# Causal rotary attention plus a two-layer local-attention transformer, added to input

A Trainium2 kernel in raw Bass, and a series of changes to it. Each change is traced through the code, then its result is given.

Each turn handles two sequences of 256 tokens as four tiles of 128 tokens. `X` is normalized for both branches; one applies rotary factors and runs 16-head causal attention, the other runs two layers of 8-head attention over a 64-token window with token shift and a gated feed-forward, and `final` sums both with the input and bias. Every engine but sync walks its own stream derived from one `SCHEDULE`, in which the steps of each attention group are spread by lags. PE fills seven PSUM buffers; for each of them an `emptied` semaphore counts drains, and for each but `out`, whose groups `s_pv` counts, a `filled` semaphore counts fills; gpsimd adds one to each `emptied` at the start, and `take`, `full` and `taken` turn the use order of a turn into thresholds. Further semaphores order the SBUF buffers, sync loads `X` and the weights by DMA, and scalar stores `OUT` by DMA.

## The inputs

The reference program's inputs, by name, type and shape:

~~~text
L0_attn_input: float32 [16, 256, 128]
L0_attn_Wq: float32 [128, 128]
L0_attn_Wk: float32 [128, 128]
L0_attn_Wv: float32 [128, 128]
L0_attn_Wo: float32 [128, 128]
L0_attn_bo: float32 [128]
L0_ffn_wqkv: float32 [2, 128, 1536]
L0_ffn_q_scale: float32 [2, 64]
L0_ffn_k_scale: float32 [2, 64]
L0_ffn_wo: float32 [2, 512, 128]
L0_ffn_ln_g: float32 [2, 128]
L0_ffn_ln_b: float32 [2, 128]
L0_ffn_w1: float32 [2, 128, 682]
L0_ffn_b1: float32 [2, 682]
L0_ffn_w2: float32 [2, 341, 128]
L0_ffn_b2: float32 [2, 128]
~~~

## The kernel

This version passes the check below.

~~~python
from contextlib import ExitStack
import numpy as np
import concourse.bass as bass
from concourse import mybir
ALU = mybir.AluOpType
ACT = mybir.ActivationFunctionType
AX_X = mybir.AxisListType.X
F32 = mybir.dt.float32
BF16 = mybir.dt.bfloat16
P = 128
T = 256
PAIR = 2
TILES = PAIR * T // P
N = PAIR * T
HA, DA = 16, 8
HB, DB = 8, 64
WIN = 64
DEPTH = 2
INNER = HB * DB
CH = INNER // P
HID = 341
HC = [(0, 128), (128, 128), (256, 85)]
NEG = -1.0e30
EPS = 1e-5
LN2 = float(np.log(2.0))
def causal_position(pos):
    return 4 * (pos % 4) + pos // 4
def shape_constants():
    f = np.float32
    t = np.arange(T, dtype=f)
    theta = np.repeat(f(10000.0) ** (-np.arange(0, P, 2, dtype=f) / f(P)), 2).astype(f)
    ang = (t[:, None] * theta[None, :]).astype(f)
    cos_a, sin_a = np.cos(ang), np.sin(ang)
    sin_a[:, 0::2] *= -1
    half = np.arange(0, DB, 2, dtype=f)
    inv = (f(1.0) / f(10000.0) ** (half / f(DB))).astype(f)
    fr = (t[:, None] * inv[None, :]).astype(f)
    fr = np.concatenate([fr, fr], -1)
    base = ((half + f(0.4 * DB)) / f(1.4 * DB)).astype(f)
    sc = base[None, :] ** ((t - T // 2) / f(WIN // 2))[:, None].astype(f)
    sc = np.concatenate([sc, sc], -1).astype(f)
    sign = np.ones(DB, f)
    sign[:DB // 2] = -1
    cos_b = np.stack([np.cos(fr) * sc * 8, np.cos(fr) / sc], 1)
    sin_b = np.stack([np.sin(fr) * sign * sc * 8, np.sin(fr) * sign / sc], 1)
    halves = lambda a: a.reshape(2, P, -1).transpose(1, 0, 2).reshape(P, -1)
    row = np.arange(P)
    head = np.stack([(row // DA == causal_position(p)) / np.sqrt(DA) for p in range(HA)], 1)
    q, k = row[:, None], row[None, :]
    causal = np.where(k <= q, 0, NEG)
    open_ = np.zeros((P, P))
    first = np.where((k <= q) & (k >= q - WIN), 0, NEG)
    k2 = np.arange(WIN, T)[None, :]
    second = np.where((k2 <= q + P) & (k2 >= q + P - WIN), 0, NEG)
    parts = [
        ("ident", np.eye(P)), ("cos_a", halves(cos_a)), ("sin_a", halves(sin_a)),
        ("cos_b", halves(cos_b)), ("sin_b", halves(sin_b)), ("head", head),
        ("mask_a0", np.tile(causal, (1, 4))), ("mask_a1", np.tile(np.concatenate([open_, causal], 1), (1, 2))),
        ("mask_b0", np.tile(first, (1, 4))), ("mask_b1", np.tile(second, (1, 2))),
    ]
    at, n = {}, 0
    for name, a in parts:
        at[name] = (n, n + a.shape[1])
        n += a.shape[1]
    return at, np.ascontiguousarray(np.concatenate([a for _, a in parts], 1).astype(f))
def attention_groups():
    a, b = [], []
    for t in range(TILES):
        heads = 4 if t % 2 == 0 else 2
        for p in range(0, HA, heads):
            a.append(("a", t, p, heads, P * (1 + t % 2), 0))
        for p in range(0, HB, heads):
            b.append(("b", t, p, heads, P if t % 2 == 0 else T - WIN, 0 if t % 2 == 0 else WIN))
    return a, b
A_GROUPS, B_GROUPS = attention_groups()
GROUPS = []
def _schedule():
    out = []
    left = list(A_GROUPS)
    def att(g, layer):
        GROUPS.append((*g, layer))
        out.append(("att", len(GROUPS) - 1))
    def causal(n):
        for _ in range(n):
            if left:
                att(left.pop(0), 0)
    out += [("norm", 0), ("turn_x", 0), ("qkv_a", 0)]
    for layer in range(DEPTH):
        for t in range(TILES):
            out.append(("qkv_b", (layer, t)))
            if t >= 1:
                out.append(("turn_qk", (layer, t - 1)))
            causal(1)
        out.append(("turn_qk", (layer, TILES - 1)))
        for g in B_GROUPS:
            att(g, layer)
        out.append(("drain", 0))
        out.append(("wo", layer))
        causal(2)
        out.append(("mean", layer))
        causal(1)
        out.append(("var", layer))
        causal(2)
        for c in range(len(HC)):
            out.append(("up", (layer, c)))
            causal(1)
        out.append(("down", layer))
        if layer == DEPTH - 1:
            causal(len(left))
            out.append(("drain", 0))
    out.append(("final", 0))
    return out
SCHEDULE = _schedule()
NG = len(GROUPS)
def with_lags(**lags):
    out, last, done = [], -1, {name: 0 for name in lags}
    for item in SCHEDULE:
        if item[0] == "att":
            last = item[1]
            for name, lag in lags.items():
                while done[name] <= last - lag:
                    out.append((name, done[name]))
                    done[name] += 1
        elif item[0] == "drain":
            for name in lags:
                while done[name] <= last:
                    out.append((name, done[name]))
                    done[name] += 1
        else:
            out.append(item)
    return out
PE_ORDER = with_lags(scores=0, turn_p=2, values=3)
def tile_key(k):
    return ("out", GROUPS[k][0], GROUPS[k][6], GROUPS[k][1])
def _tile_groups():
    found = {}
    for k in range(NG):
        found.setdefault(tile_key(k), []).append(k)
    return found
TILE_GROUPS = _tile_groups()
def _bank_turns():
    turn, count = {}, {}
    def use(bank, key):
        turn[key] = (bank, count.get(bank, 0))
        count[bank] = count.get(bank, 0) + 1
    ring = 0
    for name, a in PE_ORDER:
        if name == "scores":
            use(f"scores{a % 2}", ("scores", a))
        elif name == "turn_p":
            use(f"turned{ring % 2}", ("turn_p", a))
            ring += 1
        elif name == "values":
            if TILE_GROUPS[tile_key(a)][0] == a:
                use("out_" + GROUPS[a][0], tile_key(a))
        elif name in ("turn_x", "turn_qk"):
            for part in range(2):
                use(f"turned{ring % 2}", (name, a, part))
                ring += 1
        elif name in ("qkv_a", "qkv_b"):
            use("pair", (name, a))
            use("single", (name + "_v", a))
        elif name == "up":
            use("pair", (name, a))
        elif name in ("wo", "mean", "var", "down", "final"):
            use("single", (name, a))
    return turn, count
TURN, USES = _bank_turns()
def program(nc, x, wq, wk, wv, wo_a, bo, wqkv, qs, ks, wo, lg, lb, w1, b1, w2, b2, consts, out):
    at, _ = shape_constants()
    turns = x.shape[0] // PAIR
    with ExitStack() as ctx:
        def sb(name, shape, dt=F32):
            return ctx.enter_context(nc.sbuf_tensor(name, shape, dt))
        def sem(name):
            return ctx.enter_context(nc.semaphore(name))
        CONST = sb("CONST", [P, consts.shape[1]])
        def table(name):
            return CONST[:, at[name][0]:at[name][1]]
        MASKS = sb("MASKS", [P, at["mask_b1"][1] - at["mask_a0"][0]], BF16)
        def mask(name):
            return MASKS[:, at[name][0] - at["mask_a0"][0]:at[name][1] - at["mask_a0"][0]]
        IDENT = table("ident")
        IDENT_B = sb("IDENT_B", [P, P], BF16)
        MEAN = sb("MEAN", [P, P])
        WA = sb("WA", [P, 4, P])
        WAT = sb("WAT", [P, 4, P])
        WQKV = sb("WQKV", [P, DEPTH, 3 * INNER])
        WO = sb("WO", [P, DEPTH, CH, P])
        W1 = sb("W1", [P, DEPTH, 2 * HID])
        W2 = sb("W2", [P, DEPTH, len(HC), P])
        B1 = sb("B1", [P, DEPTH, 2, len(HC)])
        COLS = sb("COLS", [P, 3, DEPTH])
        BO = sb("BO", [P, P])
        QKS = sb("QKS", [P, DEPTH, 2, DB])
        COS_B = sb("COS_B", [P, DEPTH, 2, 2, DB])
        SIN_B = sb("SIN_B", [P, DEPTH, 2, 2, DB])
        EPSC = sb("EPSC", [P, 1])
        LNB = sb("LNB", [P, 1])
        X = sb("X", [P, TILES, P])
        XR = sb("XR", [P, N])
        XN = sb("XN", [P, TILES, P])
        ROT1 = sb("ROT1", [P, TILES, P])
        ROT2 = sb("ROT2", [P, TILES, P])
        RX = sb("RX", [P, TILES, P])
        STATS = sb("STATS", [P, TILES, 6])
        WAITED = sb("WAITED", [P, 1])
        MV = sb("MV", [P, TILES, 2])
        LNV = sb("LNV", [P, TILES])
        RSTD = sb("RSTD", [P, TILES])
        XT = [sb(f"XT{n}", [P, N]) for n in range(3)]
        H = sb("H", [P, PAIR, T + 1])
        RXT = sb("RXT", [P, N])
        QA = sb("QA", [P, N])
        KA = sb("KA", [P, N])
        KMA = sb("KMA", [P, HA, N])
        VA = sb("VA", [P, TILES, HA * 32])
        OA = sb("OA", [P, N])
        SQ = sb("SQ", [P, 2 * INNER])
        NN = sb("NN", [P, 4, 2 * HB])
        AN = sb("AN", [P, 2 * INNER])
        T1 = sb("T1", [P, 2 * INNER])
        T2 = sb("T2", [P, 2 * INNER])
        QKR = sb("QKR", [P, 2 * INNER])
        QB = sb("QB", [P, CH, N])
        KMB = sb("KMB", [P, CH, 2, N])
        VB = sb("VB", [P, TILES, INNER])
        OB = sb("OB", [P, CH, N])
        PROB = [sb(f"PROB{n}", [P, 512]) for n in range(2)]
        PROB_L = [sb(f"PROB_L{n}", [P, 2, T]) for n in range(2)]
        PT = [sb(f"PT{n}", [P, 512]) for n in range(2)]
        NMAX = sb("NMAX", [P, 2, 4])
        SUM = sb("SUM", [P, 2, 4])
        RSUM = sb("RSUM", [P, 2, 4])
        HCEN = ROT1[:, :, :].rearrange("p t e -> p (t e)")
        HSQ = ROT2[:, :, :].rearrange("p t e -> p (t e)")
        HLN = RXT
        HRS = KA
        HN = RX[:, :, :].rearrange("p t e -> p (t e)")
        HG = sb("HG", [P, N])
        GEL = sb("GEL", [P, N])
        HIDT = sb("HIDT", [P, len(HC), N])
        OUT = sb("OUT", [P, TILES, P])
        bank = {name: ctx.enter_context(nc.psum_tensor("ps_" + name, [P, w], F32)) for name, w in
                (("scores0", 512), ("scores1", 512), ("turned0", 512), ("turned1", 512), ("pair", 1024),
                 ("single", 512), ("out", 512))}
        bank["out_a"] = bank["out"]
        bank["out_b"] = bank["out"]
        names = ("scores0", "scores1", "turned0", "turned1", "pair", "single", "out")
        filled = {n: sem("filled_" + n) for n in names}
        emptied = {n: sem("emptied_" + n) for n in names}
        s_load, s_weights, s_store = sem("x_loaded"), sem("weights_loaded"), sem("out_stored")
        s_ones, s_masks, s_wat, s_wturn = sem("constants_ready"), sem("masks_ready"), sem("wat_ready"), sem("w_turned")
        s_tab = sem("tables_ready")
        s_mv, s_lnv, s_rstd, s_xn = sem("mv_ready"), sem("lnv_ready"), sem("rstd_ready"), sem("xn_ready")
        s_stats = sem("stats_ready")
        s_rot, s_rx, s_xr = sem("rot_ready"), sem("rx_ready"), sem("xr_ready")
        s_h, s_rxt = sem("h_ready"), sem("rxt_ready")
        s_qa, s_kma, s_va = sem("qa_ready"), sem("kma_ready"), sem("va_ready")
        s_sq, s_n2r, s_n2, s_ln, s_rn, s_an = (sem(n) for n in ("sq_ready", "n2_raw", "n2_ready", "n2_ln", "rn_ready", "an_ready"))
        s_t1, s_t2, s_qkr = sem("t1_ready"), sem("t2_ready"), sem("qkr_ready")
        s_qb, s_kmb, s_vb = sem("qb_ready"), sem("kmb_ready"), sem("vb_ready")
        s_max, s_exp, s_rs, s_prob, s_pt, s_pv = (sem(n) for n in ("max_ready", "exp_ready", "rsum_ready", "prob_ready", "pt_ready", "pt_used"))
        s_tp = sem("prob_used")
        s_oa, s_ob = sem("oa_ready"), sem("ob_ready")
        s_x1, s_h2, s_cen, s_hsq, s_hln, s_hrs, s_hn, s_hg = (sem(n) for n in (
            "x1_ready", "h2_ready", "centred", "hsq_ready", "hln_ready", "hrs_ready", "hn_ready", "hg_ready"))
        s_gel, s_hid, s_x2, s_out = sem("gelu_ready"), sem("hidden_ready"), sem("x2_ready"), sem("out_ready")
        block = ctx.enter_context(nc.Block())
        x_view = x.rearrange("(i b) (h p) e -> i p (b h) e", b=PAIR, p=P)
        out_view = out.rearrange("(i b) (h p) e -> i p (b h) e", b=PAIR, p=P)
        WEIGHT_LOADS = [0]
        def bank_name(key):
            b = TURN[key][0]
            return "out" if b.startswith("out") else b
        order, per = {}, {n: 0 for n in names}
        for key, (b, _) in TURN.items():
            n = bank_name(key)
            order[key] = per[n]
            per[n] += 1
        def take(e, i, key):
            n = bank_name(key)
            e.wait_ge(emptied[n], i * per[n] + order[key] + 1)
            return bank[n]
        def full(e, i, key):
            n = bank_name(key)
            e.wait_ge(filled[n], i * per[n] + order[key] + 1)
            return bank[n]
        def taken(e, i, key):
            n = bank_name(key)
            e.wait_ge(emptied[n], i * per[n] + order[key] + 2)
        def turn_before(e, i):
            e.wait_ge(emptied["single"], i * per["single"] + 1)
        def tile_tokens(t):
            return slice(t * P, (t + 1) * P)
        def probs(k):
            kind, t, p0, heads, keys, k0, layer = GROUPS[k]
            if kind == "b" and t % 2 == 1:
                return PROB_L[k % 2][:, :, k0:k0 + keys]
            return PROB[k % 2][:, 0:heads * keys].rearrange("p (h k) -> p h k", h=heads)
        def prob_block(k, h, kb):
            kind, t, p0, heads, keys, k0, layer = GROUPS[k]
            if kind == "b" and t % 2 == 1:
                return PROB_L[k % 2][:, h, kb * P:(kb + 1) * P]
            return PROB[k % 2][:, h * keys + kb * P:h * keys + (kb + 1) * P]
        def evac_engine(k):
            return "act" if k % 4 == 0 else "dve"
        def evac(e, i, k):
            b = full(e, i, ("turn_p", k))
            if k >= 2:
                e.wait_ge(s_pv, i * NG + k - 1)
            kind, t, p0, heads, keys, k0, layer = GROUPS[k]
            done = emptied[bank_name(("turn_p", k))]
            if e.engine == mybir.EngineType.Activation:
                e.activation(PT[k % 2][:, :], b[:, :], ACT.Copy).then_inc(done, 1)
            else:
                e.tensor_copy(PT[k % 2][:, :], b[:, :]).then_inc(done, 1)
        @block.sync
        def _(sp):
            def load(dst, src):
                sp.dma_start(dst, src).then_inc(s_weights, 16)
                WEIGHT_LOADS[0] += 1
            sp.dma_start(CONST[:, :], consts).then_inc(s_weights, 16)
            WEIGHT_LOADS[0] += 1
            for n, w in enumerate((wq, wk, wv, wo_a)):
                load(WA[:, n, :], w)
            load(BO[:, :], bo.rearrange("(a n) -> a n", a=1).to_broadcast([P, P]))
            for layer in range(DEPTH):
                load(QKS[:, layer, 0, :], qs[layer:layer + 1, :].to_broadcast([P, DB]))
                load(QKS[:, layer, 1, :], ks[layer:layer + 1, :].to_broadcast([P, DB]))
                load(WQKV[:, layer, :], wqkv[layer])
                load(WO[:, layer, :, :], wo[layer].rearrange("(c p) n -> p c n", p=P))
                load(W1[:, layer, :], w1[layer])
                for c, (a, m) in enumerate(HC):
                    load(W2[0:m, layer, c, :], w2[layer, a:a + m, :])
                    for g in range(2):
                        load(B1[0:m, layer, g, c:c + 1], b1[layer, g * HID + a:g * HID + a + m].rearrange("(p a) -> p a", a=1))
                for n, v in enumerate((lg, lb, b2)):
                    load(COLS[:, n, layer:layer + 1], v[layer].rearrange("(p a) -> p a", a=1))
            sp.dma_start(X[:, :, :], x_view[0]).then_inc(s_load, 16)
            with sp.Fori(1, turns) as i:
                sp.wait_ge(s_xn, i * TILES)
                sp.wait_ge(s_xr, i)
                sp.dma_start(X[:, :, :], x_view[i]).then_inc(s_load, 16)
        NW = WEIGHT_LOADS
        @block.gpsimd
        def _(pool):
            for n in names:
                pool.sem_inc(emptied[n], 1)
            pool.sem_inc(s_store, 1)
            pool.memset(MEAN[:, :], 1.0 / P).then_inc(s_ones, 1)
            pool.memset(EPSC[:, :], EPS).then_inc(s_ones, 1)
            pool.memset(LNB[:, :], 10 * LN2).then_inc(s_ones, 1)
            pool.memset(H[:, :, :], 0.0).then_inc(s_ones, 1)
            pool.memset(KMB[:, :, :, :], 0.0).then_inc(s_ones, 1)
            pool.memset(VA[:, :, :], 0.0).then_inc(s_ones, 1)
            pool.memset(PROB_L[0][:, :, :], 0.0).then_inc(s_ones, 1)
            pool.memset(PROB_L[1][:, :, :], 0.0).then_inc(s_ones, 1)
            pool.wait_ge(s_weights, 16 * NW[0])
            with pool.Fori(0, turns) as i:
                for name, a in with_lags(norm_p=0):
                    if name == "norm":
                        pool.wait_ge(s_load, 16 * i + 16)
                        turn_before(pool, i)
                        pool.tensor_tensor(XR[:, :].rearrange("p (t e) -> p t e", e=P), X[:, :, :],
                                           BO[:, None, :].to_broadcast([P, TILES, P]), ALU.add).then_inc(s_xr, 1)
                        pool.wait_ge(s_xn, i * TILES + TILES)
                        for u in range(PAIR):
                            r1 = ROT1[:, 2 * u:2 * u + 2, :]
                            xn = XN[:, 2 * u:2 * u + 2, :]
                            cos = table("cos_a").rearrange("p (h e) -> p h e", e=P)
                            sin = table("sin_a").rearrange("p (h e) -> p h e", e=P)
                            pool.tensor_tensor(r1, xn, cos, ALU.mult).then_inc(s_rot, 1)
                            for odd in range(2):
                                pool.tensor_tensor(ROT2[:, 2 * u:2 * u + 2, odd::2], xn[:, :, 1 - odd::2],
                                                   sin[:, :, odd::2], ALU.mult).then_inc(s_rot, 1)
                        pool.wait_ge(s_rot, i * 6 + 6)
                        pool.tensor_tensor(RX[:, :, :], ROT1[:, :, :], ROT2[:, :, :], ALU.add).then_inc(s_rx, 1)
                    elif name == "qkv_b":
                        layer, t = a
                        n = layer * TILES + t
                        taken(pool, i, ("qkv_b", a))
                        pool.tensor_tensor(T1[:, :].rearrange("p (s h d) -> p s h d", s=2, d=DB),
                                           AN[:, :].rearrange("p (s h d) -> p s h d", s=2, d=DB),
                                           COS_B[:, layer, t % 2, :, None, :].to_broadcast([P, 2, HB, DB]),
                                           ALU.mult).then_inc(s_t1, 1)
                        pool.wait_ge(s_t1, i * 8 + n + 1)
                        pool.wait_ge(s_t2, i * 16 + 2 * n + 2)
                        if n == 0:
                            turn_before(pool, i)
                        else:
                            pl, pt = (n - 1) // TILES, (n - 1) % TILES
                            full(pool, i, ("turn_qk", (pl, pt), 1))
                        pool.tensor_tensor(QKR[:, :], T1[:, :], T2[:, :], ALU.add).then_inc(s_qkr, 1)
                    elif name == "norm_p":
                        kind, t, p0, heads, keys, k0, layer = GROUPS[a]
                        pool.wait_ge(s_rs, i * NG + a + 1)
                        v = probs(a)
                        pool.tensor_tensor(v, v, RSUM[:, a % 2, 0:heads, None].to_broadcast([P, heads, keys]),
                                           ALU.mult).then_inc(s_prob, 1)
        @block.scalar
        def _(act):
            act.wait_ge(s_weights, 16 * NW[0])
            act.wait_ge(s_ones, 8)
            with act.Fori(0, turns) as i:
                for name, a in with_lags(exp=0, evac=2):
                    if name == "norm":
                        act.wait_ge(s_mv, i * TILES + TILES)
                        act.activation(LNV[:, :], MV[:, :, 1], ACT.Ln, bias=EPSC[:, 0:1]).then_inc(s_lnv, 1)
                        act.wait_ge(s_lnv, i + 1)
                        act.activation(RSTD[:, :], LNV[:, :], ACT.Exp, scale=-0.5).then_inc(s_rstd, 1)
                    elif name == "turn_x":
                        b = full(act, i, ("turn_x", 0, 0))
                        turn_before(act, i)
                        act.activation(XT[0][:, :], b[:, :], ACT.Copy).then_inc(s_h, 1)
                        bt = b[:, :].rearrange("p (u t) -> p u t", u=PAIR)
                        act.activation(H[0:64, :, 0:T], bt[0:64], ACT.Copy).then_inc(s_h, 1)
                        act.activation(H[64:P, :, 1:T + 1], bt[64:P], ACT.Copy).then_inc(emptied[bank_name(("turn_x", 0, 0))], 1)
                    elif name == "qkv_a":
                        b = full(act, i, ("qkv_a", 0))
                        act.activation(QA[:, :], b[:, 0:N], ACT.Copy).then_inc(s_qa, 1)
                        act.activation(KA[:, :], b[:, N:2 * N], ACT.Copy).then_inc(emptied["pair"], 1)
                    elif name == "qkv_b":
                        layer, t = a
                        n = layer * TILES + t
                        b = full(act, i, ("qkv_b", a))
                        act.activation(SQ[:, :], b[:, :], ACT.Square).then_inc(s_sq, 1)
                        b = full(act, i, ("qkv_b_v", a))
                        act.activation(VB[:, t, :], b[:, :], ACT.Copy).then_inc(emptied["single"], 1)
                        act.wait_ge(s_n2, i * 8 + n + 1)
                        act.activation(NN[:, 2, :], NN[:, 1, :], ACT.Ln, scale=float(2 ** 20)).then_inc(s_ln, 1)
                        act.wait_ge(s_ln, i * 8 + n + 1)
                        act.activation(NN[:, 3, :], NN[:, 2, :], ACT.Exp, bias=LNB[:, 0:1], scale=-0.5).then_inc(s_rn, 1)
                    elif name == "turn_qk":
                        layer, t = a
                        b = full(act, i, ("turn_qk", a, 0))
                        act.activation(QB[:, :, tile_tokens(t)], b[:, :].rearrange("p (c q) -> p c q", c=CH),
                                       ACT.Copy).then_inc(emptied[bank_name(("turn_qk", a, 0))], 1)
                    elif name == "exp":
                        kind, t, p0, heads, keys, k0, layer = GROUPS[a]
                        act.wait_ge(s_max, i * NG + a + 1)
                        if a >= 2:
                            full(act, i, ("turn_p", a - 2))
                        b = bank[f"scores{a % 2}"]
                        v = probs(a)
                        for h in range(heads):
                            ins = act.activation(v[:, h, :], b[:, h * keys:(h + 1) * keys], ACT.Exp,
                                                 bias=NMAX[:, a % 2, h:h + 1], accum_out=SUM[:, a % 2, h:h + 1])
                        ins.then_inc(emptied[f"scores{a % 2}"], 1)
                    elif name == "evac":
                        if evac_engine(a) == "act":
                            evac(act, i, a)
                    elif name == "var":
                        taken(act, i, ("mean", a))
                        act.activation(HSQ[:, :], HCEN[:, :], ACT.Square).then_inc(s_hsq, 1)
                        b = full(act, i, ("var", a))
                        act.activation(HLN[:, :], b[:, :], ACT.Ln, bias=EPSC[:, 0:1]).then_inc(emptied["single"], 1)
                        taken(act, i, ("var", a))
                        act.activation(HRS[:, :], HLN[:, :], ACT.Exp, scale=-0.5).then_inc(s_hrs, 1)
                    elif name == "up":
                        layer, c = a
                        m = HC[c][1]
                        n = layer * len(HC) + c
                        b = full(act, i, ("up", a))
                        act.activation(GEL[0:m, :], b[0:m, N:2 * N], ACT.Gelu,
                                       bias=B1[0:m, layer, 1, c:c + 1]).then_inc(s_gel, 1)
                taken(act, i, ("final", 0))
                act.dma_start(out_view[i], OUT[:, :, :]).then_inc(s_store, 16)
            act.wait_ge(s_store, 16 * turns + 1)
        @block.vector
        def _(dve):
            def shift(src, done):
                v = src[:, :].rearrange("p (u t) -> p u t", u=PAIR)
                dve.tensor_copy(H[0:64, :, 0:T], v[0:64])
                dve.tensor_copy(H[64:P, :, 1:T + 1], v[64:P]).then_inc(done, 1)
            dve.wait_ge(s_weights, 16 * NW[0])
            dve.wait_ge(s_ones, 8)
            a0, a1 = at["mask_a0"][0], at["mask_b1"][1]
            dve.tensor_copy(MASKS[:, :], CONST[:, a0:a1]).then_inc(s_masks, 1)
            dve.tensor_copy(IDENT_B[:, :], IDENT).then_inc(s_masks, 1)
            dve.wait_ge(s_wturn, 1)
            dve.tensor_copy(WAT[:, :, :], bank["turned0"][:, :].rearrange("p (w e) -> p w e", w=4)).then_inc(s_wat, 1)
            for layer in range(DEPTH):
                for hf in range(2):
                    tabs = [table(n).rearrange("p (h s d) -> p h s d", h=2, s=2)[:, hf] for n in ("cos_b", "sin_b")]
                    dve.tensor_tensor(COS_B[:, layer, hf], tabs[0], QKS[:, layer], ALU.mult).then_inc(s_tab, 1)
                    for o in range(2):
                        d, s = slice(32 * o, 32 * o + 32), slice(32 - 32 * o, 64 - 32 * o)
                        dve.tensor_tensor(SIN_B[:, layer, hf, :, d], tabs[1][:, :, d], QKS[:, layer, :, s],
                                          ALU.mult).then_inc(s_tab, 1)
            dve.wait_ge(s_tab, 12)
            with dve.Fori(0, turns) as i:
                for name, a in with_lags(max=0, rsum=1, evac=2, tile=3):
                    if name == "norm":
                        dve.wait_ge(s_load, 16 * i + 16)
                        turn_before(dve, i)
                        for t in range(TILES):
                            dve.bn_stats(STATS[:, t, :], X[:, t, :]).then_inc(s_stats, 1)
                        dve.wait_ge(s_stats, i * TILES + TILES)
                        dve.memset(WAITED[:, :], 0.0)
                        for t in range(TILES):
                            dve.bn_aggr(MV[:, t, :], STATS[:, t, :]).then_inc(s_mv, 1)
                        dve.wait_ge(s_rstd, i + 1)
                        for t in range(TILES):
                            dve.tensor_scalar(XN[:, t, :], X[:, t, :], MV[:, t, 0:1], RSTD[:, t:t + 1],
                                              ALU.subtract, ALU.mult).then_inc(s_xn, 1)
                    elif name == "turn_x":
                        b = full(dve, i, ("turn_x", 0, 1))
                        dve.tensor_copy(RXT[:, :], b[:, :]).then_inc(emptied[bank_name(("turn_x", 0, 1))], 1)
                    elif name == "qkv_a":
                        b = full(dve, i, ("qkv_a_v", 0))
                        for t in range(TILES):
                            va = VA[:, t, :].rearrange("p (j c) -> p j c", j=4)
                            v = b[:, t * P:(t + 1) * P].rearrange("p (j c) -> p j c", j=4)
                            dve.tensor_copy(va[:, :, 0:120].rearrange("p j (q c) -> p j q c", c=40)[:, :, :, 0:DA],
                                            v[:, :, 0:24].rearrange("p j (q c) -> p j q c", c=DA))
                            ins = dve.tensor_copy(va[:, :, 120:128], v[:, :, 24:32])
                        ins.then_inc(emptied["single"], 1)
                        taken(dve, i, ("qkv_a", 0))
                        for p in range(HA):
                            dve.tensor_scalar(KMA[:, p, :], KA[:, :], table("head")[:, p:p + 1], None,
                                              ALU.mult).then_inc(s_kma, 1)
                    elif name == "qkv_b":
                        layer, t = a
                        n = layer * TILES + t
                        dve.wait_ge(s_sq, i * 8 + n + 1)
                        dve.tensor_reduce(NN[:, 0, :], SQ[:, :].rearrange("p (h d) -> p h d", d=DB), AX_X,
                                          ALU.add).then_inc(s_n2r, 1)
                        dve.wait_ge(s_n2r, i * 8 + n + 1)
                        dve.tensor_scalar(NN[:, 1, :], NN[:, 0, :], 1e-24, None, ALU.max).then_inc(s_n2, 1)
                        dve.wait_ge(s_rn, i * 8 + n + 1)
                        if n:
                            dve.wait_ge(s_t1, i * 8 + n)
                        b = bank["pair"]
                        dve.tensor_tensor(AN[:, :].rearrange("p (h d) -> p h d", d=DB),
                                          b[:, :].rearrange("p (h d) -> p h d", d=DB),
                                          NN[:, 3, :, None].to_broadcast([P, 2 * HB, DB]), ALU.mult).then_inc(emptied["pair"], 1)
                        taken(dve, i, ("qkv_b", a))
                        if n:
                            dve.wait_ge(s_qkr, i * 8 + n)
                        an = AN[:, :].rearrange("p (s h d) -> p s h d", s=2, d=DB)
                        t2 = T2[:, :].rearrange("p (s h d) -> p s h d", s=2, d=DB)
                        for o in range(2):
                            d, s = slice(32 * o, 32 * o + 32), slice(32 - 32 * o, 64 - 32 * o)
                            dve.tensor_tensor(t2[:, :, :, d], an[:, :, :, s],
                                              SIN_B[:, layer, t % 2, :, None, d].to_broadcast([P, 2, HB, 32]),
                                              ALU.mult).then_inc(s_t2, 1)
                    elif name == "turn_qk":
                        layer, t = a
                        b = full(dve, i, ("turn_qk", a, 1))[:, :].rearrange("p (c q) -> p c q", c=CH)
                        dve.tensor_copy(KMB[0:64, :, 0, tile_tokens(t)], b[0:64])
                        dve.tensor_copy(KMB[64:P, :, 1, tile_tokens(t)], b[64:P]).then_inc(
                            emptied[bank_name(("turn_qk", a, 1))], 1)
                    elif name == "max":
                        kind, t, p0, heads, keys, k0, layer = GROUPS[a]
                        b = full(dve, i, ("scores", a))
                        dve.tensor_reduce(NMAX[:, a % 2, 0:heads],
                                          b[:, 0:heads * keys].rearrange("p (h k) -> p h k", h=heads), AX_X,
                                          ALU.max, negate=True).then_inc(s_max, 1)
                    elif name == "rsum":
                        heads = GROUPS[a][3]
                        taken(dve, i, ("scores", a))
                        if a >= 2:
                            dve.wait_ge(s_prob, i * NG + a - 1)
                        dve.reciprocal(RSUM[:, a % 2, 0:heads], SUM[:, a % 2, 0:heads]).then_inc(s_rs, 1)
                    elif name == "evac":
                        if evac_engine(a) == "dve":
                            evac(dve, i, a)
                    elif name == "tile":
                        key = tile_key(a)
                        if TILE_GROUPS[key][-1] == a:
                            t = GROUPS[a][1]
                            dve.wait_ge(s_pv, i * NG + a + 1)
                            b = bank["out"]
                            if GROUPS[a][0] == "a":
                                dve.tensor_copy(OA[:, tile_tokens(t)], b[:, 0:P]).then_inc(emptied["out"], 1)
                            else:
                                dve.tensor_copy(OB[:, :, tile_tokens(t)], b[:, :].rearrange("p (c q) -> p c q", c=CH)
                                                ).then_inc(emptied["out"], 1)
                    elif name == "wo":
                        b = full(dve, i, ("wo", a))
                        dve.tensor_tensor(XT[1][:, :], XT[2 * a][:, :], b[:, :], ALU.add).then_inc(emptied["single"], 1)
                        taken(dve, i, ("wo", a))
                        shift(XT[1], s_h2)
                    elif name == "mean":
                        b = full(dve, i, ("mean", a))
                        dve.tensor_tensor(HCEN[:, :].rearrange("p (u t) -> p u t", u=PAIR), H[:, :, 0:T],
                                          b[:, :].rearrange("p (u t) -> p u t", u=PAIR), ALU.subtract).then_inc(emptied["single"], 1)
                    elif name == "var":
                        dve.wait_ge(s_hrs, i * DEPTH + a + 1)
                        dve.tensor_tensor(HN[:, :], HCEN[:, :], HRS[:, :], ALU.mult).then_inc(s_hn, 1)
                        dve.wait_ge(s_hn, i * DEPTH + a + 1)
                        dve.tensor_scalar(HG[:, :], HN[:, :], COLS[:, 0, a:a + 1], COLS[:, 1, a:a + 1],
                                          ALU.mult, ALU.add).then_inc(s_hg, 1)
                    elif name == "up":
                        layer, c = a
                        m = HC[c][1]
                        n = layer * len(HC) + c
                        dve.wait_ge(s_gel, i * 6 + n + 1)
                        dve.scalar_tensor_tensor(out=HIDT[0:m, c, :], in0=bank["pair"][0:m, 0:N],
                                                 scalar=B1[0:m, layer, 0, c:c + 1], in1=GEL[0:m, :],
                                                 op0=ALU.add, op1=ALU.mult).then_inc(emptied["pair"], 1)
                    elif name == "down":
                        b = full(dve, i, ("down", a))
                        dve.scalar_tensor_tensor(out=XT[2][:, :], in0=b[:, :], scalar=COLS[:, 2, a:a + 1],
                                                 in1=XT[1][:, :], op0=ALU.add, op1=ALU.add).then_inc(emptied["single"], 1)
                        if a + 1 < DEPTH:
                            taken(dve, i, ("down", a))
                            shift(XT[2], s_x1)
                    elif name == "final":
                        b = full(dve, i, ("final", 0))
                        dve.wait_ge(s_store, 16 * i + 1)
                        dve.tensor_tensor(OUT[:, :, :], b[:, :].rearrange("p (t e) -> p t e", t=TILES),
                                          XR[:, :].rearrange("p (t e) -> p t e", t=TILES), ALU.add).then_inc(emptied["single"], 1)
        @block.tensor
        def _(pe):
            pe.wait_ge(s_weights, 16 * NW[0])
            for w in range(4):
                ins = pe.transpose(bank["turned0"][:, w * P:(w + 1) * P], WA[:, w, :], IDENT)
            ins.then_inc(s_wturn, 1)
            pe.wait_ge(s_wat, 1)
            pe.wait_ge(s_masks, 2)
            pe.wait_ge(s_ones, 8)
            last_b = [[key for key in TILE_GROUPS if key[1] == "b" and key[2] == layer][-1] for layer in range(DEPTH)]
            last_a = [key for key in TILE_GROUPS if key[1] == "a"][-1]
            with pe.Fori(0, turns) as i:
                for name, a in PE_ORDER:
                    if name == "turn_x":
                        for part, (src, ready, per_turn) in enumerate(((XN, s_xn, TILES), (RX, s_rx, 1))):
                            pe.wait_ge(ready, i * per_turn + per_turn)
                            b = take(pe, i, ("turn_x", 0, part))
                            for t in range(TILES):
                                ins = pe.transpose(b[:, tile_tokens(t)], src[:, t, :], IDENT)
                            ins.then_inc(filled[bank_name(("turn_x", 0, part))], 1)
                    elif name == "qkv_a":
                        taken(pe, i, ("turn_x", 0, 1))
                        b = take(pe, i, ("qkv_a", 0))
                        for w in range(2):
                            ins = pe.matmul(b[:, w * N:(w + 1) * N], WAT[:, w, :], RXT[:, :], start=True, stop=True)
                        ins.then_inc(filled["pair"], 1)
                        taken(pe, i, ("turn_x", 0, 0))
                        b = take(pe, i, ("qkv_a_v", 0))
                        for t in range(TILES):
                            ins = pe.matmul(b[:, tile_tokens(t)], XT[0][:, tile_tokens(t)], WAT[:, 2, :], start=True, stop=True)
                        ins.then_inc(filled["single"], 1)
                    elif name == "qkv_b":
                        layer, t = a
                        if layer == 1 and t == 0:
                            pe.wait_ge(s_x1, i + 1)
                        h = H[:, t // 2, (t % 2) * P:(t % 2) * P + P]
                        b = take(pe, i, ("qkv_b", a))
                        for w in range(2):
                            ins = pe.matmul(b[:, w * INNER:(w + 1) * INNER], h, WQKV[:, layer, w * INNER:(w + 1) * INNER],
                                            start=True, stop=True)
                        ins.then_inc(filled["pair"], 1)
                        b = take(pe, i, ("qkv_b_v", a))
                        pe.matmul(b[:, :], h, WQKV[:, layer, 2 * INNER:3 * INNER], start=True, stop=True
                                  ).then_inc(filled["single"], 1)
                    elif name == "turn_qk":
                        layer, t = a
                        pe.wait_ge(s_qkr, i * 8 + layer * TILES + t + 1)
                        for part in range(2):
                            b = take(pe, i, ("turn_qk", a, part))
                            for c in range(CH):
                                n = part * INNER + c * P
                                ins = pe.transpose(b[:, c * P:(c + 1) * P], QKR[:, n:n + P], IDENT)
                            ins.then_inc(filled[bank_name(("turn_qk", a, part))], 1)
                    elif name == "scores":
                        kind, t, p0, heads, keys, k0, layer = GROUPS[a]
                        tok0 = (t // 2) * T + k0
                        if kind == "a":
                            taken(pe, i, ("qkv_a", 0))
                            pe.wait_ge(s_kma, i * HA + HA)
                        else:
                            for part in range(2):
                                taken(pe, i, ("turn_qk", (layer, TILES - 1), part))
                        b = take(pe, i, ("scores", a))
                        pe.matmul(b[:, 0:heads * keys], IDENT_B[:, :], mask(f"mask_{kind}{t % 2}"), start=True, stop=False)
                        if kind == "a":
                            ins = pe.matmul(b[:, 0:heads * keys], QA[:, tile_tokens(t)],
                                            KMA[:, p0:p0 + heads, tok0:tok0 + keys], start=False, stop=True)
                        else:
                            for n in range(heads // 2):
                                ins = pe.matmul(b[:, 2 * n * keys:2 * (n + 1) * keys], QB[:, p0 // 2 + n, tile_tokens(t)],
                                                KMB[:, p0 // 2 + n, :, tok0:tok0 + keys], start=False, stop=n == heads // 2 - 1)
                        ins.then_inc(filled[bank_name(("scores", a))], 1)
                    elif name == "turn_p":
                        kind, t, p0, heads, keys, k0, layer = GROUPS[a]
                        pe.wait_ge(s_prob, i * NG + a + 1)
                        b = take(pe, i, ("turn_p", a))
                        blocks = t % 2 + 1
                        for h in range(heads):
                            for kb in range(blocks):
                                n = h * blocks + kb
                                ins = pe.transpose(b[:, n * P:(n + 1) * P], prob_block(a, h, kb), IDENT)
                        ins.then_inc(filled[bank_name(("turn_p", a))], 1)
                    elif name == "values":
                        kind, t, p0, heads, keys, k0, layer = GROUPS[a]
                        taken(pe, i, ("turn_p", a))
                        key = tile_key(a)
                        if TILE_GROUPS[key][0] == a:
                            if kind == "a":
                                taken(pe, i, ("qkv_a_v", 0))
                            else:
                                taken(pe, i, ("qkv_b_v", (layer, TILES - 1)))
                            take(pe, i, key)
                        b = bank["out"]
                        blocks = t % 2 + 1
                        for h in range(heads):
                            for kb in range(blocks):
                                n = h * blocks + kb
                                pt = PT[a % 2][:, n * P:(n + 1) * P]
                                v_tile = 2 * (t // 2) + kb
                                if kind == "a":
                                    head = causal_position(p0 + h)
                                    j, q = head // 4, head % 4
                                    ins = pe.matmul(b[32 * j:32 * j + 32, 0:P], VA[:, v_tile, 32 * head:32 * head + 32], pt,
                                                    start=q == 0 and kb == 0, stop=q == 3 and kb == blocks - 1,
                                                    tile_position=(0, 32 * j))
                                else:
                                    head = p0 + h
                                    c, s = head // 2, head % 2
                                    ins = pe.matmul(b[64 * s:64 * s + 64, c * P:(c + 1) * P],
                                                    VB[:, v_tile, DB * head:DB * head + DB], pt,
                                                    start=kb == 0, stop=kb == blocks - 1, tile_position=(0, 64 * s))
                        ins.then_inc(s_pv, 1)
                    elif name == "wo":
                        taken(pe, i, last_b[a])
                        b = take(pe, i, ("wo", a))
                        for c in range(CH):
                            ins = pe.matmul(b[:, :], WO[:, a, c, :], OB[:, c, :], start=c == 0, stop=c == CH - 1)
                        ins.then_inc(filled["single"], 1)
                    elif name == "mean":
                        pe.wait_ge(s_h2, i * DEPTH + a + 1)
                        b = take(pe, i, ("mean", a))
                        pe.matmul(b[:, :], MEAN[:, :], H[:, :, 0:T], start=True, stop=True).then_inc(filled["single"], 1)
                    elif name == "var":
                        pe.wait_ge(s_hsq, i * DEPTH + a + 1)
                        b = take(pe, i, ("var", a))
                        pe.matmul(b[:, :], MEAN[:, :], HSQ[:, :], start=True, stop=True).then_inc(filled["single"], 1)
                    elif name == "up":
                        layer, c = a
                        h0, m = HC[c]
                        pe.wait_ge(s_hg, i * DEPTH + layer + 1)
                        b = take(pe, i, ("up", a))
                        for g in range(2):
                            ins = pe.matmul(b[0:m, g * N:(g + 1) * N], W1[:, layer, g * HID + h0:g * HID + h0 + m], HG[:, :],
                                            start=True, stop=True)
                        ins.then_inc(filled["pair"], 1)
                    elif name == "down":
                        taken(pe, i, ("up", (a, len(HC) - 1)))
                        b = take(pe, i, ("down", a))
                        for c, (h0, m) in enumerate(HC):
                            ins = pe.matmul(b[:, :], W2[0:m, a, c, :], HIDT[0:m, c, :], start=c == 0, stop=c == len(HC) - 1)
                        ins.then_inc(filled["single"], 1)
                    elif name == "final":
                        taken(pe, i, last_a)
                        taken(pe, i, ("down", DEPTH - 1))
                        b = take(pe, i, ("final", 0))
                        for t in range(TILES):
                            pe.matmul(b[:, tile_tokens(t)], OA[:, tile_tokens(t)], WAT[:, 3, :], start=True, stop=False)
                            ins = pe.matmul(b[:, tile_tokens(t)], XT[2][:, tile_tokens(t)], IDENT, start=False, stop=True)
                        ins.then_inc(filled["single"], 1)
_INS = ["L0_attn_input", "L0_attn_Wq", "L0_attn_Wk", "L0_attn_Wv", "L0_attn_Wo", "L0_attn_bo", "L0_ffn_wqkv",
        "L0_ffn_q_scale", "L0_ffn_k_scale", "L0_ffn_wo", "L0_ffn_ln_g", "L0_ffn_ln_b", "L0_ffn_w1", "L0_ffn_b1",
        "L0_ffn_w2", "L0_ffn_b2"]
def kernel(**inputs):
    import numpy as _np
    import concourse.bacc as _bacc
    from concourse import mybir as _mybir
    from concourse.bass_utils import run_bass_kernel_spmd as _run
    nc = _bacc.Bacc("TRN2", target_bir_lowering=False, num_devices=1)
    arrays, args = {}, []
    for name in _INS:
        a = _np.ascontiguousarray(inputs[name])
        arrays[f"in_{name}"] = a
        args.append(nc.dram_tensor(f"in_{name}", a.shape, _mybir.dt.from_np(a.dtype), kind="ExternalInput").ap())
    _, c = shape_constants()
    arrays["in_constants"] = c
    args.append(nc.dram_tensor("in_constants", c.shape, _mybir.dt.float32, kind="ExternalInput").ap())
    out = nc.dram_tensor("out_0", inputs["L0_attn_input"].shape, _mybir.dt.float32, kind="ExternalOutput")
    program(nc, *args, out.ap())
    r = _run(nc, [arrays], core_ids=[0])
    return _np.asarray(r.results[0]["out_0"])
~~~

## The check

Each version is built for the chip and then run in the instruction-level simulator with its race detector on. The run must end, and the outputs must be finite and agree with the reference within bounds. A version can fail by a data race (a PSUM bank conflict among them), a semaphore race, a deadlock, NaN or inf, wrong values, a read of memory that it has not written, or a refusal by the build. The simulator fills memory that was never written with NaN and refuses most reads of bytes that still belong to an earlier tile.

## Change 1, to the kernel above

~~~diff
--- before.py
+++ after.py
@@ -232,11 +232,11 @@
         NMAX = sb("NMAX", [P, 2, 4])
         SUM = sb("SUM", [P, 2, 4])
         RSUM = sb("RSUM", [P, 2, 4])
-        HCEN = ROT1[:, :, :].rearrange("p t e -> p (t e)")
-        HSQ = ROT2[:, :, :].rearrange("p t e -> p (t e)")
-        HLN = RXT
-        HRS = KA
-        HN = RX[:, :, :].rearrange("p t e -> p (t e)")
+        HCEN = sb("HCEN", [P, N])
+        HSQ = sb("HSQ", [P, N])
+        HLN = sb("HLN", [P, N])
+        HRS = sb("HRS", [P, N])
+        HN = sb("HN", [P, N])
         HG = sb("HG", [P, N])
         GEL = sb("GEL", [P, N])
         HIDT = sb("HIDT", [P, len(HC), N])
~~~

The change gives HCEN, HSQ, HLN, HRS and HN their own SBUF buffers in place of views of ROT1, ROT2, RXT, KA and RX. Two things are to be checked: whether all buffers together fit in the SBUF bytes usable per partition, and whether every write to the five new buffers is ordered after the last read of their previous contents across layers and turns.

The tensors declared from `CONST` to `RSUM` take 195,564 bytes per partition before padding; `KMA` with 32,768, `KMB` with 16,384, `CONST` with 12,352 and `WQKV` with 12,288 are the largest. Each new buffer is `[P, N]` in float32, 2,048 bytes, so the five raise the sum to 205,804, and `HG` and `GEL` raise it to 209,900. The SBUF page of the Trainium skill gives 224 KiB per partition less 16 KiB of DMA scratch, which is 212,992 bytes. At most 3,092 bytes are left, and `HIDT = sb("HIDT", [P, len(HC), N])` asks for 3 × 512 × 4 = 6,144.

At the second place, `s_hrs` follows the reads of `HSQ` and `HLN` and scalar's read of `HCEN`. `s_hn` follows vector's reads of `HCEN` and `HRS`, and `s_hg` follows the read of `HN`. Vector waits for the first two, and for the third through `s_gel` in `up`, before the next layer's `mean`. That order holds, but allocation stops at `HIDT` before any instruction runs.

Verdict: the build refuses it.

Result: the version was refused by the build.

~~~text
AssertionError: ran out of SBUF while allocating tensor HIDT (dt.float32[128, 3, 512]); need 6144B, have 2752B (base=226592, top=229344)
  line 782, in kernel: program(nc, *args, out.ap())
  line 242, in program: HIDT = sb("HIDT", [P, len(HC), N])
  line 174, in sb: return ctx.enter_context(nc.sbuf_tensor(name, shape, dt))
~~~

## Change 2, to the kernel above

~~~diff
--- before.py
+++ after.py
@@ -280,7 +280,7 @@
             per[n] += 1
         def take(e, i, key):
             n = bank_name(key)
-            e.wait_ge(emptied[n], i * per[n] + order[key] + 1)
+            e.wait_ge(emptied[n], i * per[n] + order[key])
             return bank[n]
         def full(e, i, key):
             n = bank_name(key)
@@ -288,9 +288,9 @@
             return bank[n]
         def taken(e, i, key):
             n = bank_name(key)
-            e.wait_ge(emptied[n], i * per[n] + order[key] + 2)
+            e.wait_ge(emptied[n], i * per[n] + order[key] + 1)
         def turn_before(e, i):
-            e.wait_ge(emptied["single"], i * per["single"] + 1)
+            e.wait_ge(emptied["single"], i * per["single"])
         def tile_tokens(t):
             return slice(t * P, (t + 1) * P)
         def probs(k):
@@ -345,9 +345,6 @@
         NW = WEIGHT_LOADS
         @block.gpsimd
         def _(pool):
-            for n in names:
-                pool.sem_inc(emptied[n], 1)
-            pool.sem_inc(s_store, 1)
             pool.memset(MEAN[:, :], 1.0 / P).then_inc(s_ones, 1)
             pool.memset(EPSC[:, :], EPS).then_inc(s_ones, 1)
             pool.memset(LNB[:, :], 10 * LN2).then_inc(s_ones, 1)
@@ -466,7 +463,7 @@
                                        bias=B1[0:m, layer, 1, c:c + 1]).then_inc(s_gel, 1)
                 taken(act, i, ("final", 0))
                 act.dma_start(out_view[i], OUT[:, :, :]).then_inc(s_store, 16)
-            act.wait_ge(s_store, 16 * turns + 1)
+            act.wait_ge(s_store, 16 * turns)
         @block.vector
         def _(dve):
             def shift(src, done):
@@ -609,7 +606,7 @@
                             shift(XT[2], s_x1)
                     elif name == "final":
                         b = full(dve, i, ("final", 0))
-                        dve.wait_ge(s_store, 16 * i + 1)
+                        dve.wait_ge(s_store, 16 * i)
                         dve.tensor_tensor(OUT[:, :, :], b[:, :].rearrange("p (t e) -> p t e", t=TILES),
                                           XR[:, :].rearrange("p (t e) -> p t e", t=TILES), ALU.add).then_inc(emptied["single"], 1)
         @block.tensor
~~~

The change drops the starting increments that gpsimd gives the emptied semaphores and s_store, and lowers by one the thresholds that counted them. Two things are to be checked: whether every wait in take, taken and turn_before still needs exactly the drains that it stands for, and whether the waits on s_store still keep OUT from being rewritten before the previous store has landed.

`single` has 18 uses a turn: one `qkv_a_v`, eight `qkv_b_v`, two each of `wo`, `mean`, `var` and `down`, and one `final`. Each use has one drain that increments `emptied["single"]`, and the other banks pair uses with drains in the same way. `take` waits for `i * per[n] + order[key]`, the number of uses before this one, so the first use of turn 0 waits for 0. `taken` adds 1, which is the key's own drain. `turn_before` waits for 18 × i, all drains of earlier turns. Every use starts with its `take`, so a later drain cannot be counted in place of an earlier one.

`s_store` now rises by 16 for each `act.dma_start(out_view[i], OUT[:, :, :])`. Scalar issues store i after `taken(act, i, ("final", 0))`, and vector's `final` of turn i waits for `16 * i` before it writes `OUT`. Only i stores have been issued by then, so the threshold needs all 16 increments of each. `16 * turns` at the end needs every store in full.

Verdict: it passes the check.

Result: the version passed the check.

## Change 3, on top of change 2

~~~diff
--- before.py
+++ after.py
@@ -337,8 +337,7 @@
                         load(B1[0:m, layer, g, c:c + 1], b1[layer, g * HID + a:g * HID + a + m].rearrange("(p a) -> p a", a=1))
                 for n, v in enumerate((lg, lb, b2)):
                     load(COLS[:, n, layer:layer + 1], v[layer].rearrange("(p a) -> p a", a=1))
-            sp.dma_start(X[:, :, :], x_view[0]).then_inc(s_load, 16)
-            with sp.Fori(1, turns) as i:
+            with sp.Fori(0, turns) as i:
                 sp.wait_ge(s_xn, i * TILES)
                 sp.wait_ge(s_xr, i)
                 sp.dma_start(X[:, :, :], x_view[i]).then_inc(s_load, 16)
~~~

The change removes the separate first load of X and starts the sync loop at turn 0, so that one loop issues every load. Two things are to be checked: whether the waits on s_xn and s_xr are satisfied at turn 0 with nothing yet produced, and whether in later turns they hold the load until all readers of X have finished.

`s_xn` and `s_xr` start at 0, and at `i = 0` the lines `sp.wait_ge(s_xn, i * TILES)` and `sp.wait_ge(s_xr, i)` ask for 0 and 0. Load 0 is issued without any producer having run. The loop then issues loads 0 to `turns - 1`, one per turn, which is the same set as one separate load and `turns - 1` in the loop.

For turn i the thresholds are 4i and i. `X` is read in each turn by one gpsimd add, which raises `s_xr` by 1, by four `bn_stats`, and by four `tensor_scalar` instructions, which raise `s_xn` by 4. The `tensor_scalar` group waits on `s_rstd`; scalar raises that after `s_mv`, and `bn_aggr` raises `s_mv` after the wait for all four `bn_stats`. Reaching 4i and i therefore means that every reader of turn i − 1 is done.

Neither count can run ahead, because both vector and gpsimd wait for `16 * i + 16` on `s_load` before they touch `X` in turn i, and that needs load i itself. `X` is overwritten only when it is free.

Verdict: it passes the check.

Result: the version passed the check.

## Change 4, on top of change 3

~~~diff
--- before.py
+++ after.py
@@ -204,7 +204,6 @@
         ROT2 = sb("ROT2", [P, TILES, P])
         RX = sb("RX", [P, TILES, P])
         STATS = sb("STATS", [P, TILES, 6])
-        WAITED = sb("WAITED", [P, 1])
         MV = sb("MV", [P, TILES, 2])
         LNV = sb("LNV", [P, TILES])
         RSTD = sb("RSTD", [P, TILES])
@@ -463,6 +462,16 @@
                 taken(act, i, ("final", 0))
                 act.dma_start(out_view[i], OUT[:, :, :]).then_inc(s_store, 16)
             act.wait_ge(s_store, 16 * turns)
+        def evac(e, i, k):
+            b = full(e, i, ("turn_p", k))
+            if k >= 2:
+                e.wait_ge(s_pv, i * NG + k - 1)
+            kind, t, p0, heads, keys, k0, layer = GROUPS[k]
+            done = emptied[bank_name(("turn_p", k))]
+            if e.engine == mybir.EngineType.Activation:
+                e.activation(PT[k % 2][:, :], b[:, :], ACT.Copy).then_inc(done, 1)
+            else:
+                e.tensor_copy(PT[k % 2][:, :], b[:, :]).then_inc(done, 1)
         @block.vector
         def _(dve):
             def shift(src, done):
@@ -492,9 +501,8 @@
                         turn_before(dve, i)
                         for t in range(TILES):
                             dve.bn_stats(STATS[:, t, :], X[:, t, :]).then_inc(s_stats, 1)
-                        dve.wait_ge(s_stats, i * TILES + TILES)
-                        dve.memset(WAITED[:, :], 0.0)
                         for t in range(TILES):
+                            dve.wait_ge(s_stats, i * TILES + t + 1)
                             dve.bn_aggr(MV[:, t, :], STATS[:, t, :]).then_inc(s_mv, 1)
                         dve.wait_ge(s_rstd, i + 1)
                         for t in range(TILES):
~~~

The change removes WAITED and its memset, puts an s_stats wait before each bn_aggr in place of one wait for all tiles, and defines evac a second time before the vector block. Two things are to be checked: whether evac issues the same waits and copies for both engines that call it, and whether each s_stats threshold covers the bn_stats that writes the STATS slice read.

The two definitions of `evac` agree line by line: `full(e, i, ("turn_p", k))`, then for `k >= 2` the wait for `i * NG + k - 1` on `s_pv`, then one copy into `PT[k % 2]` that increments the bank's `emptied`. `NG` is 48, and `evac_engine` gives the 12 groups with `k % 4 == 0` to scalar and 36 to vector. The test on `e.engine` selects `activation` for the one and `tensor_copy` for the other. The `s_pv` threshold is the increment of `values` for group k − 2, the earlier user of that `PT` buffer. Whichever definition a block calls, each group gets the same waits and one drain.

The four `bn_stats` of turn i raise `s_stats` from 4i to 4i + 4 in tile order, since VectorE's queue is strict FIFO by the PSUM page of the Trainium skill. The wait for `i * TILES + t + 1` is met once tile t has been counted, and the `bn_aggr` behind it reads `STATS[:, t, :]` alone. `s_mv` still rises by 4 a turn, as scalar expects.

Verdict: it passes the check.

Result: the version passed the check.
